# A change to a kernel

A Trainium2 kernel in raw Bass. Each change is traced through the code before it is run; then its result is given, and at the end why.

## The inputs

From the reference program:

~~~python
kernel_name = 'mk_hybrid_d1_jaxref_r8_9d45ff'
~~~

The reference program's inputs, by name, type and shape:

~~~text
L0_attn_a_x: float32 [8, 256, 128]
L0_attn_a_norm_scale: float32 [128]
L0_attn_a_in_w: float32 [128, 512]
L0_attn_a_in_b: float32 [512]
L0_attn_a_conv_w: float32 [4, 256]
L0_attn_a_conv_b: float32 [256]
L0_attn_a_xproj_w: float32 [256, 96]
L0_attn_a_dt_w: float32 [64, 256]
L0_attn_a_dt_b: float32 [256]
L0_attn_a_A_log: float32 [256, 16]
L0_attn_a_D: float32 [256]
L0_attn_a_out_w: float32 [256, 128]
L0_attn_a_out_b: float32 [128]
L0_attn_b_W_uv: float32 [128, 640]
L0_attn_b_b_uv: float32 [640]
L0_attn_b_gamma: float32 [2, 128]
L0_attn_b_beta: float32 [2, 128]
L0_attn_b_W_out: float32 [256, 128]
L0_attn_b_b_out: float32 [128]
L0_ffn_router_w: float32 [128, 8]
L0_ffn_w_gate: float32 [8, 128, 352]
L0_ffn_w_up: float32 [8, 128, 352]
L0_ffn_w_down: float32 [8, 352, 128]
~~~

## The kernel

This version passes the check below. Parts that the changes do not touch are left out, as marked.

~~~python
from contextlib import ExitStack
import concourse.bass as bass
from concourse import mybir
ALU = mybir.AluOpType
ACT = mybir.ActivationFunctionType
AX = mybir.AxisListType
F32 = mybir.dt.float32
F32R = mybir.dt.float32r
BF16 = mybir.dt.bfloat16
I32 = mybir.dt.int32
U32 = mybir.dt.uint32
P = 128
H = 128
T = 256
NC = T // P
IT = 2
NS = 16
KC = 4
RK = 64
# ... lines 20 to 30 stand in the diff
RMS_EPS = 1e-6
V_NS, V_INB, V_CW, V_CB, V_DTB, V_ALOG, V_D, V_OUTB = 0, 1, 5, 13, 15, 17, 49, 51
# ... lines 33 to 72 stand in the diff
    return [(name, (r, w)) for name in ("r_logits", "r_max", "r_exp", "r_prob", "r_top", "r_index", "r_weight")]
def attention_steps(a, b):
# ... lines 75 to 141 stand in the diff
        ones_row = sb("ones_row", [1, P])
        neghalf = sb("neghalf", [P, NC])
        iota_i = sb("iota_i", [P, NE], I32)
        iota8 = sb("iota8", [P, NE])
# ... lines 146 to 163 stand in the diff
        wo = sb("wo", [P, 2, H])
        rw_raw = sb("rw_raw", [P, NE])
# ... lines 166 to 187 left out
        bc_s = sb("bc_s", [96, 2, T], BF16)
# ... lines 189 to 199 stand in the diff
        xs = {f"x{k}_{b}": sb(f"x{k}_{b}", [P, NC, H]) for k in (1, 2, 3) for b in (0, 1)}
# ... lines 201 to 205 left out
        xhi = {k: sb(f"xhi_{k}", [P, T], F32R) for k in (0, 1, "A")}
        xlo = {k: sb(f"xlo_{k}", [P, T], F32R) for k in (0, 1, "A")}
# ... lines 208 to 218 left out
        w2 = sb("w2", [P, NC, 2])
# ... lines 220 to 245 stand in the diff
                    share[name](arg)
        def block_of(ctx2, schedule, loads, stores, first):
            block = ctx2.enter_context(nc.Block())
            @block.sync
            def _(sp):
                def load(k):
                    row, b, before = loads[k]
                    if before:
                        sp.wait_ge(s["m_x1"], before)
                    rows = x[bass.ds(row * T, T), :]
                    sp.dma_start(xin[:, b], rows.rearrange("(c p) h -> p c h", p=P)).then_inc(s["d_x"], 16)
# ... lines 257 to 271 stand in the diff
                else:
# ... lines 273 to 279 stand in the diff
                    sp.wait_ge(s["d_out"], 16 * len(stores))
            @block.gpsimd
            def _(pool):
# ... lines 283 to 288 stand in the diff
                    pool.wait_ge(s["w_zero"], 2)
                    nc.gpsimd.affine_select(out=ident[:], in_=ident[:], compare_op=ALU.not_equal, fill=1.0, base=0,
                                            pattern=[[-1, P]], channel_multiplier=1).then_inc(s["w_const"], 1)
                    pool.wait_ge(s["w_const"], 1)
                def split_weights(_):
                    for q in range(3):
# ... lines 295 to 297 left out
                        nc.gpsimd.affine_select(out=part, in_=part, compare_op=ALU.not_equal, fill=1.0, base=0,
# ... lines 299 to 311 stand in the diff
                def n_pow(arg):
                    pool.wait_ge(s["n_var"], arg[0] + 1)
                    nc.gpsimd.tensor_tensor(n_r[:], n_ve[:], neghalf[:], ALU.pow).then_inc(s["n_rstd"], 1)
                def m_dx(arg):
                    p, b = arg
                    pool.wait_ge(s["m_delta"], p + 1)
                    nc.gpsimd.tensor_tensor(dx[:, b], delta[:, b], h[:, b], ALU.mult).then_inc(s["m_dx"], 1)
                def sum_states(arg):
# ... lines 320 to 324 left out
                    nc.gpsimd.tensor_tensor(yacc[:, b], st[:, (i - 1) % NST] if n == 1 else yacc[:, b], st[:, i % NST],
                                            ALU.add).then_inc(s["m_yacc"], 1)
                def m_gate(arg):
# ... lines 328 to 366 stand in the diff
                def m_eh(arg):
# ... lines 368 to 409 left out
                def m_yT(arg):
                    act.wait_ge(s["m_out"], arg[0] + 1)
                    nc.scalar.activation(yT[:], mambaps[:, 0:T], ACT.Identity, bias=v(V_OUTB)).then_inc(s["m_yT"], 1)
                def n_hi(arg):
                    l, _, dst = arg
                    act.wait_ge(s["n_xt"], l + 1)
                    nc.scalar.copy(xhi[dst][:], chainps[:, 0:T]).then_inc(s["n_hi"], 1)
# ... lines 417 to 446 stand in the diff
                    nc.scalar.activation(at_bz[:], chainps[:, 0:T], ACT.Identity, bias=bias, scale=0.5)
                    nc.scalar.activation(at_bt[:], chainps[:, 0:T], ACT.Tanh, bias=bias, scale=0.5).then_inc(s["a_eb"], 1)
                def a_eu(arg):
                    act.wait_ge(s["a_pu"], arg[0] + 1)
                    for a in range(2):
                        bias = hv(V_UVB + a)
                        nc.scalar.activation(at_uz[:, a], two(chainps)[:, a], ACT.Identity, bias=bias, scale=0.5)
                        ins = nc.scalar.activation(at_ut[:, a], two(chainps)[:, a], ACT.Tanh, bias=bias, scale=0.5)
# ... lines 455 to 461 stand in the diff
                def a_woT(arg):
                    act.wait_ge(s["a_wo"], arg[0] + 1)
# ... lines 464 to 471 stand in the diff
                chain = [0]
                def mark(ins):
                    chain[0] += 1
                    ins.then_inc(s["v_chain"], 1)
                    return chain[0]
                def link():
                    dve.wait_ge(s["v_chain"], chain[0])
                def setup(_):
# ... lines 480 to 484 left out
                    nc.vector.tensor_scalar(half[:], vec[:], 0.5, None, ALU.mult).then_inc(s["w_half"], 1)
                    dve.wait_ge(s["w_A"], 1)
# ... lines 487 to 493 stand in the diff
                    link()
# ... lines 495 to 516 left out
                def conv_tap(k):
                    def tap(arg):
# ... lines 519 to 522 left out
                        for it in range(IT):
# ... lines 524 to 526 left out
                            else:
                                ins = nc.vector.scalar_tensor_tensor(out=dst, in0=src, scalar=w, in1=dst,
# ... lines 529 to 563 left out
                sp_mark = [0]
                def m_u(arg):
                    dve.wait_ge(s["m_e"], arg[0] + 1)
# ... lines 567 to 591 stand in the diff
                    i = u * NS + n
                    dve.wait_ge(s["m_dA"], i + 1)
                    dve.wait_ge(s["m_dbx"], i + 1)
                    if i >= NST:
                        old_u, old_n = divmod(i - NST, NS)
# ... lines 597 to 610 stand in the diff
                    dve.wait_ge(s["m_yacc"], (u + 1) * (NS - 1))
                    for it in range(IT):
                        ins = nc.vector.scalar_tensor_tensor(out=yacc[:, b, it], in0=h[:, b, it], scalar=v(V_D + it),
# ... lines 614 to 664 left out
                def r_weight(arg):
# ... lines 666 to 670 left out
                    for c in range(NC):
                        for j, mk in ((0, m1), (1, m2)):
                            mark(nc.vector.tensor_scalar(mk[:, c, :], iota8[:], idxf[:, c, j:j + 1], w2[:, c, j:j + 1],
# ... lines 674 to 692 stand in the diff
                def a_b(arg):
                    dve.wait_ge(s["a_eb"], arg[0] + 1)
                    silu2(at_base[:], at_bt[:], at_bz[:], "a_b")
                def a_qk(arg):
                    dve.wait_ge(s["a_b"], arg[0] + 1)
                    for j, dst in ((0, at_q), (1, at_k)):
                        ins = nc.vector.tensor_scalar(dst[:], at_base[:], v(V_GAMMA + j), v(V_BETA + j), ALU.mult, ALU.add)
# ... lines 700 to 713 stand in the diff
                    dve.wait_ge(s["a_tr"], a + 1)
# ... lines 715 to 717 left out
                run_schedule({"setup": setup, "m_stats": m_stats, "m_norm": m_norm, "m_lo": m_lo, "m_conv0": conv_tap(0),
                              "m_conv1": conv_tap(1), "m_conv2": conv_tap(2), "m_conv3": conv_tap(3), "m_g": m_g,
# ... lines 720 to 727 stand in the diff
                reader = {"chain": None, "mamba": None}
                def free(bank):
                    if reader[bank]:
                        sem, value = reader[bank]
                        pe.wait_ge(s[sem], value)
                def transposes(bank, src):
                    for c in range(NC):
                        ins = nc.tensor.transpose(bank[:, c * P:(c + 1) * P], src[:, c * P:(c + 1) * P], ident[:])
                    return ins
                def three(bank, w, xv, start=True):
                    nc.tensor.matmul(bank, w[0], xv[0], start=start, stop=False)
                    nc.tensor.matmul(bank, w[0], xv[1], start=False, stop=False)
                    return nc.tensor.matmul(bank, w[1], xv[0], start=False, stop=True)
# ... lines 741 to 773 left out
                def m_dt(arg):
# ... lines 775 to 780 left out
                    ins.then_inc(s["m_dt"], 1)
# ... lines 782 to 802 stand in the diff
                    if first:
# ... lines 804 to 821 left out
                def r_logits(arg):
# ... lines 823 to 826 left out
                    for c in range(NC):
                        cols = slice(c * P, (c + 1) * P)
                        ins = three(chainps[:, T + c * NE:T + (c + 1) * NE], (xhi[w][:, cols], xlo[w][:, cols]),
# ... lines 830 to 874 stand in the diff
                    three(chainps[:, 0:T], (uv_hi[:, 4 * P:5 * P], uv_lo[:, 4 * P:5 * P]),
                          (xa[0][:], xa[1][:])).then_inc(s["a_pb"], 1)
                    reader["chain"] = ("a_eb", arg[0] + 1)
                def a_pu(arg):
                    free("chain")
                    for a in range(2):
                        cols = slice(a * P, (a + 1) * P)
# ... lines 882 to 901 left out
                def a_av(arg):
# ... lines 903 to 909 left out
                    reader["chain"] = ("a_ua", arg[0] + 1)
# ... lines 911 to 917 stand in the diff
                    transposes(chainps[:, T:2 * T], at_oT).then_inc(s["a_tr"], 1)
# ... lines 919 to 925 stand in the diff
        with ExitStack() as ctx2:
# ... lines 927 to 935 left out
def kernel(**inputs):
# ... lines 937 to 951 left out
    laid = {
# ... lines 953 to 956 left out
        "dt_w": w[a + "dt_w"],
# ... lines 958 to 964 stand in the diff
        "router_w": w[f + "router_w"],
# ... lines 966 to 968 left out
    for name, array in laid.items():
        arrays[name] = np.ascontiguousarray(array)
        args.append(nc.dram_tensor(name, array.shape, mybir.dt.from_np(array.dtype), kind="ExternalInput").ap())
# ... lines 972 to 975 left out
~~~

## The check

Each version is built for the chip and then run in the instruction-level simulator with its race detector on. The run must end, and the outputs must be finite and agree with the reference within bounds. A version can fail by a data race, a semaphore race, a deadlock, NaN or inf, wrong values, a read of memory that it has not written, or a refusal by the build. The simulator fills memory that was never written with NaN and refuses most reads of bytes that still belong to an earlier tile.

## Change 1, to the kernel above

~~~diff
--- before.py
+++ after.py
@@ -20,11 +20,10 @@
 XP = RK + 2 * NS
 NE = 8
 FI = 352
-NJ = NE * FI // P
-NP = NJ // 2
-NT = NE * NC
-RING = 4
-RJ = RING * FI // P
+NB = -(-FI // P)
+FP = NB * P
+NP = NE * NB // 2
+RING = 6
 NDA = 4
 NST = 3
 EPS = 1e-5
@@ -33,40 +32,37 @@
 V_UVB, V_GAMMA, V_BETA, V_WOB, V_END = 52, 55, 57, 59, 60
 SEMS = """
  d_vecs d_x d_inw d_xpw d_dtw d_outw d_gate d_up d_down d_uv d_vb d_wo d_rw d_out
- w_zero w_const w_sel w_A w_half w_inhi w_inlo w_hi w_lo w_iota v_chain a_chain
+ w_zero w_pad w_const w_sel w_A w_half w_inhi w_inlo w_hi w_lo w_iota v_chain a_chain
  m_var m_rstd m_xm m_xt m_hi m_lo m_ph m_eh m_pg m_eg m_g m_conv m_cth m_h m_xp m_xe m_sel m_dt m_z
  m_e m_u m_ln m_delta m_dx m_bc m_dA m_dbx m_scan m_p m_yacc m_y m_yg m_out m_yT m_ot m_x1
  n_var n_rstd n_xm n_xt n_hi n_lo r_lg r_sub r_exp r_w
- f_G f_U f_th f_uc f_a f_in f_tr f_tev f_dn f_oT f_ot f_x
+ f_G f_U f_th f_uc f_a f_in f_dn f_x
  a_pb a_eb a_pu a_eu a_pv a_ev a_b a_qk a_u a_v a_sc a_rl a_sq a_av a_ua a_wo a_woT a_tr a_x
 """.split()
-def block_after(b):
-    return NC * (-(-(b + 1) * P // FI))
-def pairs_touching(e):
-    return -(-(e + 1) * FI // (2 * P))
-def spread(slots, steps, start, end):
+def place(plan, start, end, steps):
     for i, step in enumerate(steps):
-        slots[int(start + i * (end - start) / len(steps))].append(step)
+        plan.append((start + i * (end - start) / len(steps), step))
 def mamba_in(p, b):
     return [(name, (p, b)) for name in (
         "m_stats", "m_pow", "m_norm", "m_turn", "m_hi", "m_lo", "m_ph", "m_eh", "m_pg", "m_conv0", "m_eg",
         "m_conv1", "m_g", "m_conv2", "m_conv3", "m_cth", "m_h", "m_xp", "m_xe", "m_dt", "m_s0", "m_z", "m_s1",
         "m_e", "m_u", "m_s2", "m_ln", "m_c", "m_s3", "m_l", "m_delta", "m_dx")]
-def scan_steps(u, b, need):
-    steps = [("rows", (u, b, -1, need)), ("decay", (u, b, 0, need)), ("decay", (u, b, 1, need))]
+def place_scan(plan, u, b, need, start, end):
+    period = (end - start) / NS
+    plan.append((start, ("rows", (u, b, -1, need))))
     for n in range(NS):
-        steps.append(("dbx", (u, b, n, need)))
-        if n + 2 < NS:
-            steps.append(("decay", (u, b, n + 2, need)))
+        at = start + n * period
+        plan.append((start + max(n - 1.6, 0.01 * n) * period, ("decay", (u, b, n, need))))
+        plan.append((at + 0.05 * period, ("rows", (u, b, n, need))))
+        plan.append((at + 0.1 * period, ("dbx", (u, b, n, need))))
+        plan.append((at + 0.45 * period, ("scan", (u, b, n, need))))
+        plan.append((at + 0.8 * period, ("mulC", (u, b, n, need))))
         if n:
-            steps.append(("mulC", (u, b, n - 1, need)))
-        steps.append(("scan", (u, b, n, need)))
-        steps.append(("rows", (u, b, n, need)))
-        if n > 1:
-            steps.append(("sum", (u, b, n - 1, need)))
-    return steps + [("mulC", (u, b, NS - 1, need)), ("sum", (u, b, NS - 1, need))]
+            plan.append((at + 1.1 * period, ("sum", (u, b, n, need))))
 def mamba_out(u, b):
     return [(name, (u, b)) for name in ("m_skip", "m_gate", "m_out", "m_yT", "m_back", "m_res")]
+def last_pair(e):
+    return (NB * e + NB - 1) // 2
 def norm_steps(l, src, dst):
     return [(name, (l, src, dst)) for name in ("n_stats", "n_pow", "n_norm", "n_turn", "n_hi", "n_lo")]
 def route_steps(r, w):
@@ -75,67 +71,78 @@
     return [(name, (a, b)) for name in (
         "a_pb", "a_eb", "a_pu", "a_b", "a_eu", "a_qk", "a_pv", "a_u", "a_ev", "a_v", "a_sc", "a_rl", "a_sq",
         "a_av", "a_ua", "a_wo", "a_woT", "a_tr", "a_x")]
-def experts_in(slots, q, buf, old, new, start):
-    for i in range(NT):
-        slots[start + i].append(("tile", (q, i, buf)))
+def place_experts(plan, q, buf, old, new, start, end):
+    period = (end - start) / NP
     for j in range(NP):
-        at = start + block_after(2 * j + 1) + 1
-        slots[at].append(("turn", (q, j)))
-        slots[at + 1].append(("lower", (q, j)))
-    for k, name in enumerate(("f_oT", "f_turn", "f_res")):
-        slots[at + 1 + k].append((name, (q, old, new)))
-def flat(slots):
-    return [step for slot in slots for step in slot]
+        at = start + j * period
+        for lag, name in ((0.0, "gate"), (0.3, "up"), (0.4, "tanh"), (0.75, "up_copy"), (0.85, "glu"), (1.3, "inner")):
+            plan.append((at + lag * period, (name, (q, j, buf))))
+    for e in range(NE):
+        at = start + last_pair(e) * period
+        for lag, name in ((2.1, "down"), (2.7, "weigh")):
+            plan.append((at + lag * period, (name, (q, e, buf, old, new))))
+def in_order(plan):
+    return [step for _, step in sorted(plan, key=lambda entry: entry[0])]
 def first_schedule():
-    slots = [[] for _ in range(140)]
-    slots[0].append(("setup", None))
-    spread(slots, mamba_in(0, 0), 0, 16)
-    slots[17].append(("split_weights", None))
-    spread(slots, scan_steps(0, 0, 1), 18, 40)
-    spread(slots, mamba_in(1, 1), 19, 38)
-    spread(slots, mamba_out(0, 0), 40, 46)
-    slots[41].append(("split_up", None))
-    spread(slots, scan_steps(1, 1, 2), 44, 68)
-    spread(slots, norm_steps(0, "x1_0", 1) + route_steps(0, 1), 46, 52)
-    experts_in(slots, 0, 1, "x1_0", "x2_0", 52)
-    spread(slots, mamba_in(2, 0), 47, 68)
-    spread(slots, mamba_out(1, 1), 68, 74)
-    spread(slots, norm_steps(1, "x1_1", 0) + route_steps(1, 0), 74, 80)
-    return flat(slots)
+    plan = []
+    place(plan, 0, 0, [("setup", None)])
+    place(plan, 0, 20, mamba_in(0, 0))
+    place(plan, 20, 20, [("split_weights", None)])
+    place_scan(plan, 0, 0, 1, 20.5, 50)
+    place(plan, 21, 48, mamba_in(1, 1))
+    place(plan, 50, 54, mamba_out(0, 0))
+    place(plan, 47, 47, [("split_up", None)])
+    place_scan(plan, 1, 1, 2, 50, 84)
+    place(plan, 54, 58, norm_steps(0, "x1_0", 1))
+    place(plan, 58, 64, route_steps(0, 1))
+    place_experts(plan, 0, 1, "x1_0", "x2_0", 58, 86)
+    place(plan, 66, 84, mamba_in(2, 0))
+    place(plan, 86, 90, mamba_out(1, 1))
+    place(plan, 90, 98, norm_steps(1, "x1_1", 0) + route_steps(1, 0))
+    return in_order(plan)
 def middle_schedule():
-    slots = [[] for _ in range(90)]
+    plan = []
     for q, (buf, old, new) in enumerate(((0, "x1_1", "x2_1"), (1, "x2_0", "x3_0"), (0, "x1_0", "x2_0"),
                                          (1, "x2_1", "x3_1"))):
-        experts_in(slots, q, buf, old, new, q * NT)
-    spread(slots, scan_steps(0, 0, 0), 0, 24)
-    spread(slots, mamba_in(0, 1), 0, 24)
-    spread(slots, mamba_out(0, 0), 24, 28)
-    spread(slots, scan_steps(1, 1, 1), 26, 54)
-    spread(slots, mamba_in(1, 0), 28, 54)
-    spread(slots, mamba_out(1, 1), 55, 59)
-    spread(slots, norm_steps(0, "x2_0", "A") + attention_steps(0, 0) + norm_steps(1, "x2_0", 1) + route_steps(0, 1), 0, 16)
-    spread(slots, norm_steps(2, "x1_0", 0) + route_steps(1, 0), 28, 32)
-    spread(slots, norm_steps(3, "x2_1", "A") + attention_steps(1, 1), 32, 42)
-    spread(slots, norm_steps(4, "x2_1", 1) + route_steps(2, 1), 42, 48)
-    spread(slots, norm_steps(5, "x1_1", 0) + route_steps(3, 0), 59, 66)
-    return flat(slots)
+        place_experts(plan, q, buf, old, new, q * 24.2, (q + 1) * 24.2)
+    place_scan(plan, 0, 0, 0, 0, 38)
+    place(plan, 2, 38, mamba_in(0, 1))
+    place(plan, 39, 43, mamba_out(0, 0))
+    place_scan(plan, 1, 1, 1, 43, 85)
+    place(plan, 44, 80, mamba_in(1, 0))
+    place(plan, 87, 91, mamba_out(1, 1))
+    place(plan, 0, 17, norm_steps(0, "x2_0", "A") + attention_steps(0, 0))
+    place(plan, 17, 23, norm_steps(1, "x2_0", 1))
+    place(plan, 23, 29, route_steps(0, 1))
+    place(plan, 43, 47, norm_steps(2, "x1_0", 0))
+    place(plan, 47, 53, route_steps(1, 0))
+    place(plan, 54, 66, norm_steps(3, "x2_1", "A") + attention_steps(1, 1))
+    place(plan, 66, 71, norm_steps(4, "x2_1", 1))
+    place(plan, 71, 77, route_steps(2, 1))
+    place(plan, 91, 100, norm_steps(5, "x1_1", 0) + route_steps(3, 0))
+    return in_order(plan)
 def last_schedule():
-    slots = [[] for _ in range(70)]
+    plan = []
     for q, (buf, old, new) in enumerate(((0, "x1_1", "x2_1"), (1, "x2_0", "x3_0"), (0, "x2_1", "x3_1"))):
-        experts_in(slots, q, buf, old, new, q * NT)
-    spread(slots, norm_steps(0, "x2_0", "A") + attention_steps(0, 0) + norm_steps(1, "x2_0", 1) + route_steps(0, 1), 0, 16)
-    spread(slots, norm_steps(2, "x2_1", "A") + attention_steps(1, 1) + norm_steps(3, "x2_1", 0) + route_steps(1, 0),
-           22, 32)
-    return flat(slots)
+        place_experts(plan, q, buf, old, new, q * 24, (q + 1) * 24)
+    place(plan, 0, 17, norm_steps(0, "x2_0", "A") + attention_steps(0, 0))
+    place(plan, 17, 23, norm_steps(1, "x2_0", 1))
+    place(plan, 23, 28, route_steps(0, 1))
+    place(plan, 28.5, 43, norm_steps(2, "x2_1", "A") + attention_steps(1, 1))
+    place(plan, 43, 48, norm_steps(3, "x2_1", 0))
+    place(plan, 48, 53, route_steps(1, 0))
+    return in_order(plan)
 def build(nc, x, vecs, in_w, xproj_w, dt_w, out_w, gate_w, up_w, down_w, uv_w, v_b, wo_w, router_w, out):
     sequences = x.shape[0] // T
     with ExitStack() as ctx:
         def sb(name, shape, dt=F32):
             return ctx.enter_context(nc.sbuf_tensor(name, shape, dt))
+        def two(bank):
+            return bank.rearrange("p (a t) -> p a t", a=2)
         ps = ctx.enter_context(nc.psum_tensor("ps", [P, 8, 512], F32))
         s = {n: ctx.enter_context(nc.semaphore(n)) for n in SEMS}
-        psB, psC, psD = ps[:, 0, 0:T], ps[:, 0, T:2 * T], ps[:, 1, :].rearrange("p (a t) -> p a t", a=IT)
-        psG, psU, psT, psO = ps[:, 2, 0:FI], ps[:, 3, 0:FI], ps[:, 4, :].rearrange("p (j t) -> p j t", j=2), ps[:, 5, :]
+        rowps = [two(ps[:, k, :]) for k in range(2)]
+        psG, psU, psO = [two(ps[:, 2 + k, :]) for k in range(2)], two(ps[:, 4, :]), ps[:, 5, 0:NC * H]
         chainps, mambaps = ps[:, 6, :], ps[:, 7, :]
         ident = sb("ident", [P, P])
         sel = sb("sel", [96, 2 * NS, P], BF16)
@@ -146,18 +153,16 @@
         vec = sb("vec", [P, V_END])
         half = sb("half", [P, V_END])
         A = sb("A", [P, IT, NS])
-        inw_raw = sb("inw_raw", [P, 512])
         inw_hi = sb("inw_hi", [P, 512], F32R)
         inw_lo = sb("inw_lo", [P, 512], F32R)
         xpw = sb("xpw", [P, IT, XP])
         dtw = sb("dtw", [RK, IT * P])
         outw = sb("outw", [P, IT, H])
-        gate_hi = sb("gate_hi", [P, NE * FI], F32R)
-        gate_lo = sb("gate_lo", [P, NE * FI], F32R)
-        up_hi = sb("up_hi", [P, NE * FI], F32R)
-        up_lo = sb("up_lo", [P, NE * FI], F32R)
-        down = sb("down", [P, NJ, H])
-        uv_raw = sb("uv_raw", [P, 640])
+        gate_hi = sb("gate_hi", [P, NE * FP], F32R)
+        gate_lo = sb("gate_lo", [P, NE * FP], F32R)
+        up_hi = sb("up_hi", [P, NE * FP], F32R)
+        up_lo = sb("up_lo", [P, NE * FP], F32R)
+        down = sb("down", [P, NE, NB, H])
         uv_hi = sb("uv_hi", [P, 640], F32R)
         uv_lo = sb("uv_lo", [P, 640], F32R)
         vb_row = sb("vb_row", [1, 2 * P])
@@ -189,11 +194,11 @@
         sp_z = sb("sp_z", [P, IT, T])
         sp_e = sb("sp_e", [P, IT, T])
         sp_u = sb("sp_u", [P, IT, T])
-        sp_c = sb("sp_c", [P, IT, T])
         sp_ln = sb("sp_ln", [P, IT, T])
         delta = sb("delta", [P, 2, IT, T])
         dx = sb("dx", [P, 2, IT, T])
         dA = sb("dA", [P, NDA, IT, T])
+        dbx_in = sb("dbx_in", [P, 2, IT, T])
         st = sb("st", [P, NST, IT, T])
         yacc = sb("yacc", [P, 2, IT, T])
         yT = sb("yT", [P, T])
@@ -220,26 +225,25 @@
         m1 = sb("m1", [P, NC, NE])
         m2 = sb("m2", [P, NC, NE])
         wts = sb("wts", [P, 2, NC, NE])
-        th = sb("th", [P, 2, FI])
-        uc = sb("uc", [P, 2, FI])
-        ga = sb("ga", [P, 2, FI])
-        inner = sb("inner", [P, NC, RING * FI])
-        innerT = sb("innerT", [P, 2, 2, T])
-        outT = sb("outT", [P, T])
-        staging = inner[:].rearrange("p c j -> p (c j)")
+        th = sb("th", [P, 2, 2, T])
+        uc = sb("uc", [P, 2, 2, T])
+        ga = sb("ga", [P, 2, 2, T])
+        staging = sb("staging", [P, NE * FP])
+        inner = staging[:].rearrange("p (r b t) -> p r b t", r=RING, b=2)
+        raw = staging[:].rearrange("p (e f) -> p e f", e=NE)
         at_bz, at_bt, at_base = sb("at_bz", [P, T]), sb("at_bt", [P, T]), sb("at_base", [P, T])
         at_q, at_k = sb("at_q", [P, T]), sb("at_k", [P, T])
-        at_uz, at_ut, at_u = (sb(n, [P, 2, T]) for n in ("at_uz", "at_ut", "at_u"))
-        at_vt, at_v = (sb(n, [P, NC, 2 * P]) for n in ("at_vt", "at_v"))
+        at_uzt = sb("at_uzt", [P, 2, 2, T])
+        at_uz, at_ut, at_u = at_uzt[:, 0], at_uzt[:, 1], sb("at_u", [P, 2, T])
+        at_v = sb("at_v", [P, NC, 2 * P])
         at_s = sb("at_s", [P, 2, T])
-        at_ua = sb("at_ua", [P, 2, T])
+        inw_raw = at_v[:].rearrange("p c e -> p (c e)")
+        uv_raw = at_uzt[:].rearrange("p i a t -> p (i a t)")[:, 0:640]
         at_oT = sb("at_oT", [P, T])
         def v(col, n=1):
             return vec[:, col:col + n]
         def hv(col):
             return half[:, col:col + 1]
-        def two(bank):
-            return bank.rearrange("p (a t) -> p a t", a=2)
         def run_schedule(share, schedule):
             for name, arg in schedule:
                 if name in share:
@@ -257,15 +261,20 @@
                 if first:
                     sp.dma_start(vec[:], vecs).then_inc(s["d_vecs"], 16)
                     load(0)
-                    for sem, dst, src in (("d_inw", inw_raw[:], in_w), ("d_xpw", xpw[:], xproj_w),
+                    for sem, dst, src in (("d_inw", inw_raw, in_w), ("d_xpw", xpw[:], xproj_w),
                                           ("d_dtw", dtw[:], dt_w), ("d_outw", outw[:], out_w),
-                                          ("d_gate", staging, gate_w), ("d_uv", uv_raw[:], uv_w),
-                                          ("d_rw", rw_raw[:], router_w), ("d_down", down[:], down_w),
+                                          ("d_uv", uv_raw, uv_w), ("d_rw", rw_raw[:], router_w),
                                           ("d_vb", vb_row[:], v_b), ("d_wo", wo[:], wo_w)):
                         sp.dma_start(dst, src).then_inc(s[sem], 16)
                     load(1)
+                    experts = "h (e f) -> h e f"
+                    sp.dma_start(raw[:, :, 0:FI], gate_w.rearrange(experts, e=NE)).then_inc(s["d_gate"], 16)
+                    for k in range(NB):
+                        rows = min(P, FI - k * P)
+                        sp.dma_start(down[0:rows, :, k, :],
+                                     down_w[:, k * P:k * P + rows, :].rearrange("e p h -> p e h")).then_inc(s["d_down"], 16)
                     sp.wait_ge(s["w_lo"], 1)
-                    sp.dma_start(staging, up_w).then_inc(s["d_up"], 16)
+                    sp.dma_start(raw[:, :, 0:FI], up_w.rearrange(experts, e=NE)).then_inc(s["d_up"], 16)
                     load(2)
                     sp.wait_ge(s["d_vb"], 16)
                     sp.wait_ge(s["d_wo"], 16)
@@ -273,7 +282,7 @@
                     for k in range(len(loads)):
                         load(k)
                 for k, (count, row, name) in enumerate(stores):
-                    sp.wait_ge(s["f_x"], count)
+                    sp.wait_ge(s["f_x"], NE * count)
                     rows = out[bass.ds(row * T, T), :]
                     sp.dma_start(rows.rearrange("(c p) h -> p c h", p=P), xs[name][:]).then_inc(s["d_out"], 16)
                 if stores:
@@ -283,6 +292,7 @@
                 def setup(_):
                     nc.gpsimd.memset(ident[:], 0.0).then_inc(s["w_zero"], 1)
                     nc.gpsimd.memset(sel[:], 0.0).then_inc(s["w_zero"], 1)
+                    nc.gpsimd.memset(raw[:, :, FI:FP], 0.0).then_inc(s["w_pad"], 1)
                     nc.gpsimd.memset(ones_row[:], 1.0)
                     nc.gpsimd.memset(neghalf[:], -0.5)
                     nc.gpsimd.iota(iota_i[:], pattern=[[1, NE]], base=0, channel_multiplier=0).then_inc(s["w_iota"], 1)
@@ -299,13 +309,13 @@
                                                 pattern=[[-1, 2 * NS], [0, P]],
                                                 channel_multiplier=1).then_inc(s["w_sel"], 1)
                     pool.wait_ge(s["w_sel"], 3)
-                    for n, (lo, raw, hi) in enumerate(((gate_lo, staging, gate_hi), (uv_lo, uv_raw[:], uv_hi),
+                    for n, (lo, whole, hi) in enumerate(((gate_lo, staging[:], gate_hi), (uv_lo, uv_raw, uv_hi),
                                                        (rw_lo, rw_raw[:], rw_hi))):
                         pool.wait_ge(s["w_hi"], n + 1)
-                        nc.gpsimd.tensor_tensor(lo[:], raw, hi[:].bitcast(F32), ALU.subtract).then_inc(s["w_lo"], 1)
+                        nc.gpsimd.tensor_tensor(lo[:], whole, hi[:].bitcast(F32), ALU.subtract).then_inc(s["w_lo"], 1)
                 def split_up(_):
                     pool.wait_ge(s["w_hi"], 4)
-                    nc.gpsimd.tensor_tensor(up_lo[:], staging, up_hi[:].bitcast(F32), ALU.subtract).then_inc(s["w_lo"], 1)
+                    nc.gpsimd.tensor_tensor(up_lo[:], staging[:], up_hi[:].bitcast(F32), ALU.subtract).then_inc(s["w_lo"], 1)
                 def m_pow(arg):
                     pool.wait_ge(s["m_var"], arg[0] + 1)
                     nc.gpsimd.tensor_tensor(m_r[:], m_ve[:], neghalf[:], ALU.pow).then_inc(s["m_rstd"], 1)
@@ -328,39 +338,37 @@
                     u, b = arg
                     pool.wait_ge(s["m_y"], u + 1)
                     nc.gpsimd.tensor_tensor(yacc[:, b], yacc[:, b], gact[:, b], ALU.mult).then_inc(s["m_yg"], 1)
-                def tile(arg):
-                    q, i, _ = arg
-                    k, e, c = q * NT + i, i // NC, i % NC
+                def inner_step(arg):
+                    q, j, _ = arg
+                    k = q * NP + j
                     pool.wait_ge(s["f_a"], k + 1)
                     pool.wait_ge(s["f_uc"], k + 1)
-                    if e >= RING:
-                        pool.wait_ge(s["f_tr"], q * NP + pairs_touching(e - RING))
-                    elif q:
-                        pool.wait_ge(s["f_tr"], (q - 1) * NP + pairs_touching(e + RING))
-                    at = (e % RING) * FI
-                    nc.gpsimd.tensor_tensor(inner[:, c, at:at + FI], ga[:, k % 2], uc[:, k % 2],
-                                            ALU.mult).then_inc(s["f_in"], 1)
+                    if k >= RING:
+                        old_q, old_j = divmod(k - RING, NP)
+                        pool.wait_ge(s["f_dn"], old_q * NE + (2 * old_j + 1) // NB + 1)
+                    nc.gpsimd.tensor_tensor(inner[:, k % RING], ga[:, k % 2], uc[:, k % 2], ALU.mult).then_inc(s["f_in"], 1)
                 def a_sq(arg):
                     pool.wait_ge(s["a_rl"], arg[0] + 1)
                     nc.gpsimd.tensor_tensor(at_s[:], at_s[:], at_s[:], ALU.mult).then_inc(s["a_sq"], 1)
                 run_schedule({"setup": setup, "split_weights": split_weights, "split_up": split_up, "m_pow": m_pow, "n_pow": n_pow,
-                              "m_dx": m_dx, "sum": sum_states, "m_gate": m_gate, "tile": tile, "a_sq": a_sq}, schedule)
+                              "m_dx": m_dx, "sum": sum_states, "m_gate": m_gate, "inner": inner_step, "a_sq": a_sq}, schedule)
             @block.scalar
             def _(act):
                 def setup(_):
                     act.wait_ge(s["d_vecs"], 16)
                     nc.scalar.activation(A[:].rearrange("p a n -> p (a n)"), v(V_ALOG, IT * NS), ACT.Exp).then_inc(s["w_A"], 1)
                     act.wait_ge(s["d_inw"], 16)
-                    nc.scalar.copy(inw_hi[:], inw_raw[:]).then_inc(s["w_inhi"], 1)
+                    nc.scalar.copy(inw_hi[:], inw_raw).then_inc(s["w_inhi"], 1)
                     act.wait_ge(s["w_half"], 1)
                 def split_weights(_):
-                    for sem, raw, hi in (("d_gate", staging, gate_hi), ("d_uv", uv_raw[:], uv_hi),
+                    act.wait_ge(s["w_pad"], 1)
+                    for sem, whole, hi in (("d_gate", staging[:], gate_hi), ("d_uv", uv_raw, uv_hi),
                                          ("d_rw", rw_raw[:], rw_hi)):
                         act.wait_ge(s[sem], 16)
-                        nc.scalar.copy(hi[:], raw).then_inc(s["w_hi"], 1)
+                        nc.scalar.copy(hi[:], whole).then_inc(s["w_hi"], 1)
                 def split_up(_):
                     act.wait_ge(s["d_up"], 16)
-                    nc.scalar.copy(up_hi[:], staging).then_inc(s["w_hi"], 1)
+                    nc.scalar.copy(up_hi[:], staging[:]).then_inc(s["w_hi"], 1)
                 def m_hi(arg):
                     act.wait_ge(s["m_xt"], arg[0] + 1)
                     nc.scalar.activation(m_xhi[:], mambaps[:, 0:T], ACT.Copy, scale=v(V_NS)).then_inc(s["m_hi"], 1)
@@ -417,30 +425,20 @@
                 def r_exp(arg):
                     act.wait_ge(s["r_sub"], arg[0] + 1)
                     nc.scalar.activation(lg_exp[:], lg[:], ACT.Exp).then_inc(s["r_exp"], 1)
-                def tile(arg):
-                    q, i, buf = arg
-                    k, e, c = q * NT + i, i // NC, i % NC
+                def tanh(arg):
+                    q, j, _ = arg
+                    k = q * NP + j
                     act.wait_ge(s["f_G"], k + 1)
                     if k >= 2:
                         act.wait_ge(s["f_a"], k - 1)
-                    nc.scalar.activation(th[:, k % 2], psG, ACT.Tanh, scale=0.5).then_inc(s["f_th"], 1)
+                    nc.scalar.activation(th[:, k % 2], psG[k % 2], ACT.Tanh, scale=0.5).then_inc(s["f_th"], 1)
+                def up_copy(arg):
+                    q, j, _ = arg
+                    k = q * NP + j
                     act.wait_ge(s["f_U"], k + 1)
-                    if i == 0 and q + first:
-                        act.wait_ge(s["r_w"], q + first)
                     if k >= 2:
                         act.wait_ge(s["f_in"], k - 1)
-                    nc.scalar.activation(uc[:, k % 2], psU, ACT.Copy,
-                                         scale=wts[:, buf, c, e:e + 1]).then_inc(s["f_uc"], 1)
-                def turn(arg):
-                    q, j = arg
-                    i = q * NP + j
-                    act.wait_ge(s["f_tr"], i + 1)
-                    if i >= 2:
-                        act.wait_ge(s["f_dn"], i - 1)
-                    nc.scalar.copy(innerT[:, i % 2], psT).then_inc(s["f_tev"], 1)
-                def f_oT(arg):
-                    act.wait_ge(s["f_dn"], (arg[0] + 1) * NP)
-                    nc.scalar.copy(outT[:], psO[:, 0:T]).then_inc(s["f_oT"], 1)
+                    nc.scalar.copy(uc[:, k % 2], psU).then_inc(s["f_uc"], 1)
                 def a_eb(arg):
                     act.wait_ge(s["a_pb"], arg[0] + 1)
                     bias = hv(V_UVB + 2)
@@ -455,7 +453,7 @@
                     ins.then_inc(s["a_eu"], 1)
                 def a_ev(arg):
                     act.wait_ge(s["a_pv"], arg[0] + 1)
-                    nc.scalar.activation(at_vt[:], two(chainps), ACT.Tanh, scale=0.5).then_inc(s["a_ev"], 1)
+                    nc.scalar.activation(at_v[:], two(chainps), ACT.Tanh, scale=0.5).then_inc(s["a_ev"], 1)
                 def a_rl(arg):
                     act.wait_ge(s["a_sc"], arg[0] + 1)
                     nc.scalar.activation(at_s[:], two(chainps), ACT.Relu, scale=1.0 / T).then_inc(s["a_rl"], 1)
@@ -464,8 +462,8 @@
                     nc.scalar.activation(at_oT[:], chainps[:, 0:T], ACT.Identity, bias=v(V_WOB)).then_inc(s["a_woT"], 1)
                 run_schedule({"setup": setup, "split_weights": split_weights, "split_up": split_up, "m_hi": m_hi,
                               "m_eh": m_eh, "m_eg": m_eg, "m_cth": m_cth, "m_xe": m_xe, "m_z": m_z, "m_e": m_e,
-                              "m_ln": m_ln, "decay": decay, "m_yT": m_yT, "n_hi": n_hi, "r_exp": r_exp, "tile": tile,
-                              "turn": turn, "f_oT": f_oT, "a_eb": a_eb, "a_eu": a_eu, "a_ev": a_ev, "a_rl": a_rl,
+                              "m_ln": m_ln, "decay": decay, "m_yT": m_yT, "n_hi": n_hi, "r_exp": r_exp, "tanh": tanh,
+                              "up_copy": up_copy, "a_eb": a_eb, "a_eu": a_eu, "a_ev": a_ev, "a_rl": a_rl,
                               "a_woT": a_woT}, schedule)
             @block.vector
             def _(dve):
@@ -487,7 +485,7 @@
                     a = A[:].rearrange("p a n -> p (a n)")
                     nc.vector.tensor_scalar(a, a, -1.0, None, ALU.mult).then_inc(s["w_A"], 1)
                     dve.wait_ge(s["w_inhi"], 1)
-                    nc.vector.tensor_tensor(inw_lo[:], inw_raw[:], inw_hi[:].bitcast(F32), ALU.subtract).then_inc(s["w_inlo"], 1)
+                    nc.vector.tensor_tensor(inw_lo[:], inw_raw, inw_hi[:].bitcast(F32), ALU.subtract).then_inc(s["w_inlo"], 1)
                 def norm_stats(xt, bn, mv):
                     for c in range(NC):
                         mark(nc.vector.bn_stats(bn[:, c, :], xt[:, c, :]))
@@ -567,25 +565,26 @@
                     nc.vector.tensor_scalar(sp_u[:], sp_e[:], 1.0, None, ALU.add).then_inc(s["m_u"], 1)
                 def m_c(arg):
                     dve.wait_ge(s["m_u"], arg[0] + 1)
-                    sp_mark[0] = mark(nc.vector.scalar_tensor_tensor(out=sp_c[:], in0=sp_u[:], scalar=-1.0, in1=sp_e[:],
+                    sp_mark[0] = mark(nc.vector.scalar_tensor_tensor(out=sp_e[:], in0=sp_u[:], scalar=-1.0, in1=sp_e[:],
                                                                      op0=ALU.add, op1=ALU.subtract))
                 def m_l(arg):
                     dve.wait_ge(s["v_chain"], sp_mark[0])
                     dve.wait_ge(s["m_ln"], arg[0] + 1)
-                    sp_mark[0] = mark(nc.vector.tensor_tensor(sp_c[:], sp_ln[:], sp_c[:], ALU.subtract))
+                    sp_mark[0] = mark(nc.vector.tensor_tensor(sp_e[:], sp_ln[:], sp_e[:], ALU.subtract))
                 def m_delta(arg):
                     dve.wait_ge(s["v_chain"], sp_mark[0])
-                    nc.vector.scalar_tensor_tensor(out=delta[:, arg[1]], in0=sp_z[:], scalar=0.0, in1=sp_c[:],
+                    nc.vector.scalar_tensor_tensor(out=delta[:, arg[1]], in0=sp_z[:], scalar=0.0, in1=sp_e[:],
                                                    op0=ALU.max, op1=ALU.add).then_inc(s["m_delta"], 1)
                 def dbx(arg):
                     u, b, n, need = arg
                     i = u * NS + n
                     if need:
                         dve.wait_ge(s["m_dx"], need)
-                    dve.wait_ge(s["m_bc"], u * (NS + 1) + n + 1)
-                    if i:
-                        dve.wait_ge(s["m_scan"], i)
-                    nc.vector.tensor_tensor(psD, dx[:, b], psB.unsqueeze(1).broadcast_to([P, IT, T]),
+                    r = u * (NS + 1) + n
+                    dve.wait_ge(s["m_bc"], r + 1)
+                    if i > 1:
+                        dve.wait_ge(s["m_scan"], i - 1)
+                    nc.vector.tensor_tensor(dbx_in[:, i % 2], dx[:, b], rowps[r % 2][:, 0:1].broadcast_to([P, IT, T]),
                                             ALU.mult).then_inc(s["m_dbx"], 1)
                 def scan(arg):
                     u, b, n, _ = arg
@@ -597,14 +596,15 @@
                         dve.wait_ge(s["m_yacc"], old_u * (NS - 1) + max(1, old_n))
                     nc.vector.tensor_tensor_scan(out=st[:, i % NST].rearrange("p a t -> p (a t)"),
                                                  data0=dA[:, i % NDA].rearrange("p a t -> p (a t)"),
-                                                 data1=psD.rearrange("p a t -> p (a t)"), initial=0.0,
+                                                 data1=dbx_in[:, i % 2].rearrange("p a t -> p (a t)"), initial=0.0,
                                                  op0=ALU.mult, op1=ALU.add).then_inc(s["m_scan"], 1)
                 def mulC(arg):
                     u, b, n, _ = arg
                     i = u * NS + n
-                    dve.wait_ge(s["m_bc"], u * (NS + 1) + n + 2)
+                    r = u * (NS + 1) + n + 1
+                    dve.wait_ge(s["m_bc"], r + 1)
                     dve.wait_ge(s["m_scan"], i + 1)
-                    nc.vector.tensor_tensor(st[:, i % NST], st[:, i % NST], psC.unsqueeze(1).broadcast_to([P, IT, T]),
+                    nc.vector.tensor_tensor(st[:, i % NST], st[:, i % NST], rowps[r % 2][:, 1:2].broadcast_to([P, IT, T]),
                                             ALU.mult).then_inc(s["m_p"], 1)
                 def m_skip(arg):
                     u, b = arg
@@ -674,19 +674,30 @@
                                                          ALU.is_equal, ALU.mult))
                     link()
                     nc.vector.tensor_tensor(wts[:, w], m1[:], m2[:], ALU.add).then_inc(s["r_w"], 1)
-                def tile(arg):
-                    q, i, _ = arg
-                    k = q * NT + i
+                def glu(arg):
+                    q, j, _ = arg
+                    k = q * NP + j
                     dve.wait_ge(s["f_th"], k + 1)
                     if k >= 2:
                         dve.wait_ge(s["f_in"], k - 1)
-                    nc.vector.scalar_tensor_tensor(out=ga[:, k % 2], in0=th[:, k % 2], scalar=1.0, in1=psG,
+                    nc.vector.scalar_tensor_tensor(out=ga[:, k % 2], in0=th[:, k % 2], scalar=1.0, in1=psG[k % 2],
                                                    op0=ALU.add, op1=ALU.mult).then_inc(s["f_a"], 1)
-                def f_res(arg):
-                    q, old, new = arg
-                    dve.wait_ge(s["f_ot"], q + 1)
-                    nc.vector.tensor_tensor(xs[new][:], xs[old][:], two(psO[:, T:2 * T]), ALU.add).then_inc(s["f_x"], 1)
-                    dve.wait_ge(s["f_x"], q + 1)
+                def weigh(arg):
+                    q, e, buf, old, new = arg
+                    k = q * NE + e
+                    dve.wait_ge(s["f_dn"], k + 1)
+                    if e == 0 and q + first:
+                        dve.wait_ge(s["r_w"], q + first)
+                    if e:
+                        dve.wait_ge(s["f_x"], k)
+                    for c in range(NC):
+                        before = xs[new if e else old][:, c, :]
+                        ins = nc.vector.scalar_tensor_tensor(out=xs[new][:, c, :], in0=psO[:, c * H:(c + 1) * H],
+                                                             scalar=wts[:, buf, c, e:e + 1], in1=before, op0=ALU.mult,
+                                                             op1=ALU.add)
+                    ins.then_inc(s["f_x"], 1)
+                    if e == NE - 1:
+                        dve.wait_ge(s["f_x"], k + 1)
                 def silu2(dst, t, z, sem):
                     nc.vector.scalar_tensor_tensor(out=dst, in0=t, scalar=1.0, in1=z, op0=ALU.add,
                                                    op1=ALU.mult).then_inc(s[sem], 1)
@@ -700,14 +711,14 @@
                     ins.then_inc(s["a_qk"], 1)
                 def a_u(arg):
                     dve.wait_ge(s["a_eu"], arg[0] + 1)
-                    silu2(at_u[:], at_ut[:], at_uz[:], "a_u")
+                    silu2(at_u[:], at_ut, at_uz, "a_u")
                 def a_v(arg):
                     dve.wait_ge(s["a_ev"], arg[0] + 1)
-                    silu2(at_v[:], at_vt[:], two(chainps), "a_v")
+                    silu2(at_v[:], at_v[:], two(chainps), "a_v")
                 def a_ua(arg):
                     dve.wait_ge(s["a_av"], arg[0] + 1)
                     dve.wait_ge(s["a_u"], arg[0] + 1)
-                    nc.vector.scalar_tensor_tensor(out=at_ua[:], in0=at_u[:], scalar=0.5, in1=two(chainps),
+                    nc.vector.scalar_tensor_tensor(out=at_u[:], in0=at_u[:], scalar=0.5, in1=two(chainps),
                                                    op0=ALU.mult, op1=ALU.mult).then_inc(s["a_ua"], 1)
                 def a_x(arg):
                     a, b = arg
@@ -720,8 +731,8 @@
                               "m_h": m_h, "m_s0": m_s0, "m_s1": m_s1, "m_s2": m_s2, "m_s3": m_s3, "m_u": m_u, "m_c": m_c,
                               "m_l": m_l, "m_delta": m_delta, "dbx": dbx, "scan": scan, "mulC": mulC, "m_skip": m_skip,
                               "m_res": m_res, "n_stats": n_stats, "n_norm": n_norm, "n_lo": n_lo, "r_max": r_max,
-                              "r_prob": r_prob, "r_top": r_top, "r_index": r_index, "r_weight": r_weight, "tile": tile,
-                              "f_res": f_res, "a_b": a_b, "a_qk": a_qk, "a_u": a_u, "a_v": a_v, "a_ua": a_ua,
+                              "r_prob": r_prob, "r_top": r_top, "r_index": r_index, "r_weight": r_weight, "glu": glu,
+                              "weigh": weigh, "a_b": a_b, "a_qk": a_qk, "a_u": a_u, "a_v": a_v, "a_ua": a_ua,
                               "a_x": a_x}, schedule)
             @block.tensor
             def _(pe):
@@ -782,21 +793,21 @@
                     reader["mamba"] = ("m_z", p + 1)
                 def rows(arg):
                     u, b, n, need = arg
-                    i = u * NS + n
-                    if first and i < 0:
+                    r = u * (NS + 1) + n + 1
+                    if first and r == 0:
                         pe.wait_ge(s["w_sel"], 3)
                     if need and n < 0:
                         pe.wait_ge(s["m_sel"], need)
+                    used_b = u * NS + max(n, 0)
+                    used_c = u * NS + (max(n - 1, 0) if n >= 0 else -1)
+                    if used_b:
+                        pe.wait_ge(s["m_dbx"], used_b)
+                    if used_c > 0:
+                        pe.wait_ge(s["m_p"], used_c)
                     if n >= 0:
-                        pe.wait_ge(s["m_dbx"], i + 1)
-                        if i:
-                            pe.wait_ge(s["m_p"], i)
-                    elif u:
-                        pe.wait_ge(s["m_p"], u * NS)
-                    if n >= 0:
-                        ins = nc.tensor.matmul(psC, sel[:, NS + n, :], bc_s[:, b], start=True, stop=True)
+                        ins = nc.tensor.matmul(rowps[r % 2][:, 1], sel[:, NS + n, :], bc_s[:, b], start=True, stop=True)
                     if n + 1 < NS:
-                        ins = nc.tensor.matmul(psB, sel[:, n + 1, :], bc_s[:, b], start=True, stop=True)
+                        ins = nc.tensor.matmul(rowps[r % 2][:, 0], sel[:, n + 1, :], bc_s[:, b], start=True, stop=True)
                     ins.then_inc(s["m_bc"], 1)
                 def m_out(arg):
                     u, b = arg
@@ -830,45 +841,43 @@
                                     (rw_hi[:], rw_lo[:]))
                     ins.then_inc(s["r_lg"], 1)
                     reader["chain"] = ("r_sub", r + 1)
-                def tile(arg):
-                    q, i, buf = arg
-                    k, e, c = q * NT + i, i // NC, i % NC
-                    cols, wcols = slice(c * P, (c + 1) * P), slice(e * FI, (e + 1) * FI)
-                    xv = (xhi[buf][:, cols], xlo[buf][:, cols])
+                def products(bank, w, q, j, buf):
+                    for k in range(2):
+                        cols = slice((2 * j + k) * P, (2 * j + k + 1) * P)
+                        ins = three(bank[:, k], (w[0][:, cols], w[1][:, cols]), (xhi[buf][:], xlo[buf][:]))
+                    return ins
+                def gate(arg):
+                    q, j, buf = arg
+                    k = q * NP + j
+                    if k >= 2:
+                        pe.wait_ge(s["f_a"], k - 1)
+                    if first and k == 0:
+                        pe.wait_ge(s["w_lo"], 3)
+                    products(psG[k % 2], (gate_hi, gate_lo), q, j, buf).then_inc(s["f_G"], 1)
+                def up(arg):
+                    q, j, buf = arg
+                    k = q * NP + j
                     if k:
-                        pe.wait_ge(s["f_a"], k)
+                        pe.wait_ge(s["f_uc"], k)
                     elif first:
                         pe.wait_ge(s["w_lo"], 4)
-                    three(psG, xv, (gate_hi[:, wcols], gate_lo[:, wcols])).then_inc(s["f_G"], 1)
+                    products(psU, (up_hi, up_lo), q, j, buf).then_inc(s["f_U"], 1)
+                def lower(arg):
+                    q, e, *_ = arg
+                    k = q * NE + e
+                    if first and k == 0:
+                        pe.wait_ge(s["d_down"], 16 * NB)
+                    pe.wait_ge(s["f_in"], q * NP + last_pair(e) + 1)
                     if k:
-                        pe.wait_ge(s["f_uc"], k)
-                    three(psU, xv, (up_hi[:, wcols], up_lo[:, wcols])).then_inc(s["f_U"], 1)
-                def turn(arg):
-                    q, j = arg
-                    i = q * NP + j
-                    pe.wait_ge(s["f_in"], q * NT + block_after(2 * j + 1))
-                    if i:
-                        pe.wait_ge(s["f_tev"], i)
-                    for k in range(2):
-                        at = ((2 * j + k) % RJ) * P
-                        for c in range(NC):
-                            ins = nc.tensor.transpose(psT[:, k, c * P:(c + 1) * P], inner[:, c, at:at + P], ident[:])
-                    ins.then_inc(s["f_tr"], 1)
-                def lower(arg):
-                    q, j = arg
-                    i = q * NP + j
-                    if first and j == 0:
-                        pe.wait_ge(s["d_down"], 16)
-                    if j == 0 and q:
-                        pe.wait_ge(s["f_x"], q)
-                    pe.wait_ge(s["f_tev"], i + 1)
-                    for k in range(2):
-                        b = 2 * j + k
-                        ins = nc.tensor.matmul(psO[:, 0:T], down[:, b, :], innerT[:, i % 2, k], start=b == 0, stop=b == NJ - 1)
+                        pe.wait_ge(s["f_x"], k)
+                    for c in range(NC):
+                        for n in range(NB):
+                            rows = min(P, FI - n * P)
+                            pair, half_pair = divmod(NB * e + n, 2)
+                            act_in = inner[0:rows, (q * NP + pair) % RING, half_pair, c * P:(c + 1) * P]
+                            ins = nc.tensor.matmul(psO[:, c * H:(c + 1) * H], act_in, down[0:rows, e, n, :],
+                                                   start=n == 0, stop=n == NB - 1)
                     ins.then_inc(s["f_dn"], 1)
-                def f_turn(arg):
-                    pe.wait_ge(s["f_oT"], arg[0] + 1)
-                    transposes(psO[:, T:2 * T], outT).then_inc(s["f_ot"], 1)
                 xa = (xhi["A"], xlo["A"])
                 def a_pb(arg):
                     free("chain")
@@ -911,7 +920,7 @@
                 def a_wo(arg):
                     free("chain")
                     for a in range(2):
-                        ins = nc.tensor.matmul(chainps[:, 0:T], wo[:, a, :], at_ua[:, a], start=a == 0, stop=a == 1)
+                        ins = nc.tensor.matmul(chainps[:, 0:T], wo[:, a, :], at_u[:, a], start=a == 0, stop=a == 1)
                     ins.then_inc(s["a_wo"], 1)
                 def a_tr(arg):
                     pe.wait_ge(s["a_woT"], arg[0] + 1)
@@ -919,7 +928,7 @@
                     reader["chain"] = ("a_x", arg[0] + 1)
                 run_schedule({"m_turn": m_turn, "m_ph": m_ph, "m_pg": m_pg, "m_xp": m_xp, "m_dt": m_dt, "rows": rows,
                               "m_out": m_out, "m_back": m_back, "n_turn": n_turn, "r_logits": r_logits,
-                              "tile": tile, "turn": turn, "lower": lower, "f_turn": f_turn, "a_pb": a_pb, "a_pu": a_pu,
+                              "gate": gate, "up": up, "down": lower, "a_pb": a_pb, "a_pu": a_pu,
                               "a_pv": a_pv, "a_sc": a_sc, "a_av": a_av, "a_wo": a_wo, "a_tr": a_tr}, schedule)
         numbers = [semaphore.num for semaphore in s.values()]
         sems = range(min(numbers), max(numbers) + 1)
@@ -958,7 +967,7 @@
         "out_w": w[a + "out_w"].reshape(IT, P, H).transpose(1, 0, 2),
         "gate_w": w[f + "w_gate"].transpose(1, 0, 2).reshape(H, NE * FI),
         "up_w": w[f + "w_up"].transpose(1, 0, 2).reshape(H, NE * FI),
-        "down_w": w[f + "w_down"].reshape(NJ, P, H).transpose(1, 0, 2),
+        "down_w": w[f + "w_down"],
         "uv_w": w[b + "W_uv"],
         "v_b": uv_b[2 * P:4 * P].reshape(1, 2 * P),
         "wo_w": w[b + "W_out"].reshape(2, P, H).transpose(1, 0, 2),
~~~

### Trace

**Step 1. Hunks in order.**
- Constants: NB = 3, FP = 384, NP = 12, RING = 6.
- Semaphores: `w_pad` added; `f_tr f_tev f_oT f_ot` removed.
- Planning: slots become timed entries; `in_order` sorts by time only. `place_scan`, `last_pair`, `place_experts` and all three schedules are new.
- PSUM: `rowps` banks 0–1, `psG` banks 2–3, `psU` bank 4, `psO` bank 5.
- SBUF: padded gate/up/down, `dbx_in`, wider `th/uc/ga`, `inner` and `raw` as views of `staging`; `inw_raw` aliases `at_v`, `uv_raw` aliases `at_uzt`; `sp_c`, `at_vt`, `at_ua`, `innerT`, `outT` removed.
- SP: gate, down and up DMAs reshaped; stores wait `NE * count`.
- Pool: pad memset, `inner_step`. ACT: `tanh`, `up_copy`. DVE: in-place `sp_e`, `dbx`, `mulC`, `glu`, `weigh`, in-place `at_v`, `at_u`. PE: `rows`, `gate`, `up`, `lower`.
- Host: `down_w` unreshaped.

**Step 2. Space and shapes.** Per partition, growth is 4096 (gate/up) + 1024 (down) + 1024 (staging) + 4096 (`dbx_in`) + 3840 (`th/uc/ga`) = 14080 bytes. Removed are 2048 + 2560 + 2048 + 4096 + 1024 + 2048 + 2048 = 15872. The total shrinks. `staging` has 3072 elements = 6·2·256 = 8·384, so both views fit.

**Step 3. Weight loading.** Can the pads be read unwritten? Pool memsets `raw[:, :, FI:FP]` with `w_pad`, ACT waits `w_pad` and `d_gate`, and Pool waits `w_hi`. The up DMA waits `w_lo` 1, by which time both gate reads are over, and leaves the zeros in place. `down` takes three DMAs, and `pe.wait_ge(s["d_down"], 16 * NB)` waits for 48. Rows 96..127 of block 2 are not written, and `lower` reads only `0:rows`. First write of `inner` follows `f_uc`, which follows `f_U`, which follows `w_lo` 4. All ordered.

**Step 4. Row banks.** Does `rows` overwrite a bank still being read? r = 17u+n+1 reuses the bank of r−2, whose readers are `dbx` n−1 (count 16u+n) and `mulC` n−2 (count 16u+n−1). `used_b` and `used_c` are those numbers. At n = −1, u = 1: `m_dbx` 16, `m_p` 15; r−2 held B15 and C14, which agrees. At n = 0: `m_p` 16 covers C15. `dbx` reads r = 17u+n, where B n was written; `mulC` reads r = 17u+n+1, where C n was written. `dbx_in` slot i%2 waits `m_scan` i−1, so scan i−2 is done. Each DVE instruction has only one PSUM input, as the Trainium skill's PSUM page demands.

**Step 5. In-place buffers.** `m_c` and `m_l` overwrite `sp_e`; `m_delta` reads it beside `sp_z`. The lines of `m_e` and `m_z` are left out, but `m_z` already had to respect the same `m_delta` read of `sp_z`, and `m_e` follows it in the ACT list. `at_v` is rewritten by `a_ev`, which waits `a_pv`, behind the earlier `a_av` on PE. `at_u` is rewritten by `a_u` behind `a_eu` and `a_pu`, which PE issues after the old `a_wo`. These hold.

**Step 6. Expert pipeline.** `gate` k waits `f_a` k−1, meaning `glu` k−2, and `glu` waited `f_th`, so both readers of that bank are finished. `up` waits `f_uc` k. `inner` k = 6 waits `f_dn` 0+(0·2+1)//3+1 = 1, expert 0 done; pair 1 (k = 7) waits 2, since block 3 belongs to expert 1. Last pair 11 holds blocks 22 and 23, expert 7. `lower` e = 1 waits `f_in` 3 and reads pairs 1 and 2. Two groups share `psO` one after the other; the first is complete when the second's start clears bits, and data remain. Moving the routing weight after the down product is linear, so values agree.

**Step 7. Deadlock by list order.** Lags 0, 0.3, 0.4, 0.75, 0.85, 1.3, then 2.1, 2.7 put each dependency first. One exception: `sum` 15 of the first scan falls at 50.18, after `m_skip` at 50. DVE waits there for `m_yacc` 15; Pool's `sum` 15 needs `mulC` 15 at 49.6, already issued by DVE. No cycle.

**Step 8. Who orders `xhi` and `xlo` before `gate`?** `products` reads `xhi[buf]`, `xlo[buf]`. `gate` waits only `f_a` (and `w_lo` at the very first). Nothing there names `n_hi` or `n_lo`, so the ordering must come from an earlier PE step or through `f_a`; the natural one is `r_logits`, whose waits stand in left-out lines. Where does it stand in each plan?
- First: `place(plan, 58, 64, route_steps(0, 1))` is appended before `place_experts(... 58, 86)`. A tie at 58, and the stable sort keeps `r_logits` first.
- Middle: `r_logits` at 23, 47, 71; experts at 24.2, 48.4, 72.6. First again.
- Last, q = 1: 23 against 24. First.
- Last, q = 2: `place(plan, 48, 53, route_steps(1, 0))` gives `r_logits` at 48.0, and `q * 24` gives `gate` (2, 0) at 48.0. Here the `place_experts` loop runs at the top of `last_schedule`, so its entry was appended earlier. The sort key is `entry[0]` alone, so `gate` comes before `r_logits`.

**Step 9. Does any other wait cover that gate?** It uses buf 0. `norm_steps(2...)` targets "A"; `norm_steps(3, "x2_1", 0)` over 43..48 writes buf 0: `n_turn` 45.5, `n_hi` 46.33 (ACT), `n_lo` 47.17 (DVE). `gate` k = 24 waits `f_a` 23, which is `glu` k = 22 at 24+10.85·2 = 45.7, before `n_lo` on DVE. PE steps between `n_turn` and 48 are `gate` j = 11 at 46 (`f_a` 22) and `up` j = 11 at 46.6 (`f_uc` 23, `up_copy` 22 at 45.5, before `n_hi` on ACT). `down` e = 6 is at 48.2, too late. So neither the ACT write of `xhi[0]` nor the DVE write of `xlo[0]` is ordered before PE's reads. Engines synchronise only through semaphores, as the Trainium skill's architecture page says; this pair has none.

**Step 10. Weighing.** Steps 2 to 7 close. Step 9 is a missing order on every run of the last block, independent of timing: PE reads `xhi[0]`/`xlo[0]` while ACT and DVE may be writing them. Old finite contents could also give wrong values, but the race detector should meet the unordered pair first. Forecast: a data race in the last block's third expert pass.

Verdict before the run: it fails with a data race (chance of passing: 6 in 100).

### Result

The version failed with a data race.

~~~text
RaceCondition: Single-core race (core 0)
READ(xhi_0) without proper synchronization with prior op WRITE(xhi_0) which is Activation instruction #883, but this READ is only synchronized with Activation instructions through #882.
Prior Instruction I-5146 : ACT TensorCopy wait:S[n_xt]>=4 out=[dt.float32r@xhi_0_set:[[256, 128], [1, 256]]] in=[dt.float32@ps_set+3072:[[4096, 128], [1, 256]]]  update:S[n_hi]++1
Current Instruction I-6114 :  PE Matmult wait:S[f_a]>=23 out=[dt.float32@ps_set+1024:[[4096, 128], [1, 256]]] in=[dt.float32r@xhi_0_set:[[256, 128], [1, 256]], dt.float32r@gate_hi_set:[[3072, 128], [1, 128]]] start_tensor_calc=True stop_tensor_calc=False tile_size=(128, 128) tile_position=(0, 0) 
~~~

## Trying a fix

Steps 8 and 9 found this. `S[n_xt]>=4` belongs to the ACT write of `n_hi` for norm 3; `S[f_a]>=23` belongs to PE's `gate` k = 24. Its `r_logits` must precede it in the last plan; retiming that route entry does so without disturbing anything else.

~~~diff
--- before.py
+++ after.py
@@ -131,5 +131,5 @@
     place(plan, 28.5, 43, norm_steps(2, "x2_1", "A") + attention_steps(1, 1))
     place(plan, 43, 48, norm_steps(3, "x2_1", 0))
-    place(plan, 48, 53, route_steps(1, 0))
+    place(plan, 47.8, 53, route_steps(1, 0))
     return in_order(plan)
 def build(nc, x, vecs, in_w, xproj_w, dt_w, out_w, gate_w, up_w, down_w, uv_w, v_b, wo_w, router_w, out):
~~~

On PE only `r_logits` and `gate` k = 24 change places, at 47.8 and 48. `n_lo` stands at 47.17, and its inputs come from earlier PE steps, so no cycle arises. The wait of `r_logits` on `n_lo`, which would cover both halves, rests on left-out lines, but the first and middle plans likely rely on it too. A fault in the last block's tail could still show; space and counts stay unchanged. Chance of passing: 88 in 100.

The patched version passed the check.

The run bears out the cause: with `r_logits` issued before `gate` k = 24, no race is reported. The patched version was not run on a chip. The try says that `r_logits` "must precede it", but waits on `n_hi` and `n_lo` in `gate` k = 24 would also order the reads. The cover rests on left-out waits of `r_logits`, as the forecast admits. It cures the fault, giving up only that `gate`'s chance to run ahead of `r_logits`, and keeps the change.

## Why change 1 failed

The rule is the Trainium skill's architecture page: engines synchronize only through semaphores. A `gate` that names no wait on the writers of `xhi` and `xlo` must be ordered after them by an earlier PE step's waits, or through a semaphore that it does wait on, as step 9 tests for `f_a`.

In the original kernel `route_steps(1, 0)` ended before slot 32, where q = 2's tiles began; likely the waits of `r_logits` (lines left out) protected the reads.

On a chip PE could therefore multiply old or half-written `xhi[0]`; not run.

The trace in hindsight. Steps 8 and 9 decided it, and the forecast named the right block and pass.

Step 8's choice of `r_logits` as the usual protector rests on left-out lines, and so does step 5's closing of `sp_e`. The run with `r_logits` moved forward supports step 8's choice. The unordered `xlo[0]` read in step 9 is not named by the message; the patched version passes with both operands read behind `r_logits`. The passing run met no race in the weight loads, the row banks, the in-place buffers or the expert ring of steps 3 to 6, which the patch leaves unchanged.

To carry over. When a change regenerates issue order from sorted times, check each read that relied on an earlier step's waits: that step can fall behind the read, and where two start times tie, append order decides. For each such read, find the chain of semaphore waits, its own or an earlier step's on the same engine, that orders the operand's writer before it.
